# Rebasing the semaphore wait that guards reuse of the double-buffered stacked query and key tiles in a software-pipelined attention and FP8-linear block

A Trainium2 kernel in raw Bass, reviewed for correctness before it was run.

## The reference

~~~python
import numpy as np
import jax
import jax.numpy as jnp
def _softmax(x, axis=-1):
    return jax.nn.softmax(x, axis=axis)
def _gelu(x):
    return jax.nn.gelu(x, approximate=True)
def _silu(x):
    return jax.nn.silu(x)
def _sigmoid(x):
    return jax.nn.sigmoid(x)
def _layernorm(x, axis=-1, eps=1e-05):
    m = jnp.mean(x, axis=axis, keepdims=True)
    v = jnp.var(x, axis=axis, keepdims=True)
    return (x - m) / jnp.sqrt(v + eps)
def _scatter_add(tgt, idx, src, axis=0):
    return tgt.at[idx].add(src)
def _segment_sum(src, seg, n):
    return jax.ops.segment_sum(src, seg, n)
kernel_name = 'mk_seq_preln_d1_jaxref_r4_85e362'
def setup_inputs(seed: int=0):
    np.random.seed(seed)
    _w = jnp.asarray
    def _L0_attn_setup():
        import jax, jax.numpy as jnp
        import numpy as np
        B, S, D, H = (2, 512, 256, 16)
        HD = D // H
        key = jax.random.key(seed)
        ks = jax.random.split(key, 5)
        return {'x': jax.random.normal(ks[0], (B, S, D), dtype=jnp.float32), 'qkv_w': jax.random.normal(ks[1], (3 * D, D), dtype=jnp.float32) * (1.0 / np.sqrt(D)), 'qkv_b': jax.random.normal(ks[2], (3 * D,), dtype=jnp.float32) * 0.02, 'proj_w': jax.random.normal(ks[3], (D, D), dtype=jnp.float32) * (1.0 / np.sqrt(D)), 'proj_b': jax.random.normal(ks[4], (D,), dtype=jnp.float32) * 0.02}
    _L0_attn_in = _L0_attn_setup()
    def _L0_ffn_setup():
        import jax, jax.numpy as jnp
        import numpy as np
        FP8_MAX = 448.0
        key = jax.random.key(seed)
        k_x, k_w, k_b = jax.random.split(key, 3)
        B, S, IN, OUT = (4, 2048, 256, 256)
        x = jax.random.normal(k_x, (B, S, IN), dtype=jnp.float32)
        w_fp32 = jax.random.normal(k_w, (OUT, IN), dtype=jnp.float32)
        weight_fp8 = w_fp32.astype(jnp.float8_e4m3fn).astype(jnp.float32)
        bias = jax.random.normal(k_b, (OUT,), dtype=jnp.float32)
        input_scale = jnp.ones((1,), dtype=jnp.float32)
        weight_scale = jnp.ones((1,), dtype=jnp.float32)
        return {'x': x, 'weight_fp8': weight_fp8, 'bias': bias, 'input_scale': input_scale, 'weight_scale': weight_scale}
    _L0_ffn_in = _L0_ffn_setup()
    _d = {'L0_attn_x': _L0_attn_in['x'], 'L0_attn_qkv_w': _L0_attn_in['qkv_w'], 'L0_attn_qkv_b': _L0_attn_in['qkv_b'], 'L0_attn_proj_w': _L0_attn_in['proj_w'], 'L0_attn_proj_b': _L0_attn_in['proj_b'], 'L0_ffn_weight_fp8': _L0_ffn_in['weight_fp8'], 'L0_ffn_bias': _L0_ffn_in['bias'], 'L0_ffn_input_scale': _L0_ffn_in['input_scale'], 'L0_ffn_weight_scale': _L0_ffn_in['weight_scale']}
    _x0 = _d['L0_attn_x']
    _d['L0_attn_x'] = jax.random.normal(jax.random.fold_in(jax.random.key(seed), 1), (16, 512, 256), dtype=_x0.dtype)
    del _x0
    return _d
def reference(L0_attn_x, L0_attn_qkv_w, L0_attn_qkv_b, L0_attn_proj_w, L0_attn_proj_b, L0_ffn_weight_fp8, L0_ffn_bias, L0_ffn_input_scale, L0_ffn_weight_scale):
    def _L0_attn_ref(x, qkv_w, qkv_b, proj_w, proj_b):
        import jax, jax.numpy as jnp
        import numpy as np
        B, S, D, H = (2, 512, 256, 16)
        HD = D // H
        b, s, d = x.shape
        qkv = jnp.einsum('bsd,ed->bse', x, qkv_w) + qkv_b
        qkv = qkv.reshape(b, s, 3, H, HD)
        q = jnp.transpose(qkv[:, :, 0], (0, 2, 1, 3))
        k = jnp.transpose(qkv[:, :, 1], (0, 2, 1, 3))
        v = jnp.transpose(qkv[:, :, 2], (0, 2, 1, 3))
        scale = 1.0 / jnp.sqrt(jnp.asarray(HD, dtype=x.dtype))
        scores = jnp.einsum('bhqe,bhke->bhqk', q, k) * scale
        attn = jax.nn.softmax(scores, axis=-1)
        out = jnp.einsum('bhqk,bhke->bhqe', attn, v)
        out = jnp.transpose(out, (0, 2, 1, 3)).reshape(b, s, d)
        out = jnp.einsum('bsd,ed->bse', out, proj_w) + proj_b
        return out
    def _L0_ffn_ref(x, weight_fp8, bias, input_scale, weight_scale):
        import jax, jax.numpy as jnp
        import numpy as np
        FP8_MAX = 448.0
        x_q = jnp.clip(x / input_scale, -FP8_MAX, FP8_MAX)
        x_dq = x_q.astype(jnp.float8_e4m3fn).astype(x.dtype) * input_scale
        w_dq = weight_fp8 * weight_scale
        out = jnp.einsum('bsi,oi->bso', x_dq, w_dq) + bias
        return out
    x = L0_attn_x
    x = x + _L0_attn_ref(_layernorm(x, axis=-1), L0_attn_qkv_w, L0_attn_qkv_b, L0_attn_proj_w, L0_attn_proj_b)
    x = x + _L0_ffn_ref(_layernorm(x, axis=-1), L0_ffn_weight_fp8, L0_ffn_bias, L0_ffn_input_scale, L0_ffn_weight_scale)
    return x
_drawn_inputs = setup_inputs
def setup_inputs(seed=0):
    import zlib
    import numpy as np
    out = dict(_drawn_inputs(seed))
    spreads = {}
    factors = {}
    for name, (base, spread) in spreads.items():
        noise = np.random.default_rng([zlib.crc32(name.encode()), seed]).standard_normal(out[name].shape)
        drawn = base * np.exp(spread * noise) if base else spread * noise
        out[name] = jnp.asarray(drawn.astype(out[name].dtype))
    for name, factor in factors.items():
        out[name] = (out[name] * factor).astype(out[name].dtype)
    return out
~~~

## The kernel before

This version failed with a data race:

~~~text
RaceCondition: Single-core race (core 0)
WRITE(qs0) without proper synchronization with prior op READ(qs0) which is PE instruction #295, but this WRITE is only synchronized with PE instructions through #271. The current op is SDMA packets on HWDGE queue of SP (qSPDynamicHW) engines 0,1,2,3,4,5,6,7,8,9,10,11,12,13,14,15 (#84 on engine 0).
Prior Instruction I-1016 :  PE Matmult wait:S[exp_done]>=56 out=[dt.float32@ps_t_set+512:[[1024, 128], [1, 512]]] in=[dt.bfloat16@qs0_set+4608:[[8192, 99], [1, 512]], dt.bfloat16@ks0_set+4992:[[8192, 99], [1, 128]]] start_tensor_calc=True stop_tensor_calc=True tile_size=(128, 128) tile_position=(0, 0)  update:S[st_done]++1
Current Instruction I-168 :  SP DMACopy out=[dt.bfloat16@qs0_set+4096:[[8192, 16], [512, 8], [1, 512]]] in=[dt.bfloat16@parts_set+3072:[[6144, 128], [1, 1], [1, 512]]] queue=qSPDynamicHW mode=Copy oob_is_err=True cce_op=AluOpType.bypass single_packet=False ant_dge_precooked=False  update:S[stacked10]+=16
~~~

~~~python
from contextlib import ExitStack
import concourse.bass as bass
from concourse import mybir
F32 = mybir.dt.float32
BF16 = mybir.dt.bfloat16
U32 = mybir.dt.uint32
ALU = mybir.AluOpType
ACT = mybir.ActivationFunctionType
AX_X = mybir.AxisListType.X
P = 128
B, S, D, H = 16, 512, 256, 16
HD = D // H
SCALE = float(HD) ** -0.5
EPS = 1e-5
NJ = S // P
NC = D // P
HT = P // HD
NT = H // HT
Q_PARTS = [0, 0, 1, 0, 2, 1]
K_PARTS = [0, 1, 0, 2, 0, 1]
KR = HD * len(Q_PARTS)
KM = KR + 3
VW = 32
FP8_MAX = 448.0
FP8_MIN_NORMAL = 2.0 ** -6
FP8_ROUND = 1.5 * 2.0 ** 20
EXPONENT = 0x7F800000
STEPS = 32
UNITS = STEPS // 4
NSLOT = B + 3
LOOP_FROM, LOOP_TO = 4, 14
def block_kernel(nc, x, qkv_wT, qk_bT, v_bT, proj_wT, proj_b, lin_wT, lin_b, in_scale, w_scale, eye, out):
    x_d = x.rearrange("b (p j) d -> b p j d", j=NJ)
    out_d = out.rearrange("b (p j) d -> b p j d", j=NJ)
    with ExitStack() as ctx:
        def sb(name, shape, dt=F32):
            return ctx.enter_context(nc.sbuf_tensor(name, shape, dt))
        def ps(name, shape):
            return ctx.enter_context(nc.psum_tensor(name, shape, F32))
        def sem(name):
            return ctx.enter_context(nc.semaphore(name))
        wqkv = sb("wqkv", [P, NC, 3 * D])
        wproj = sb("wproj", [P, NC, D])
        wlin = sb("wlin", [P, NC, D])
        wlin_rest = sb("wlin_rest", [P, NC, D])
        wlin_p = sb("wlin_p", [P, 3, NC, D], BF16)
        b_qk = sb("b_qk", [P, 2 * NT])
        b_v = sb("b_v", [P, NT])
        b_v_rep = sb("b_v_rep", [P, NT, P])
        b_proj = sb("b_proj", [P, D])
        b_lin = sb("b_lin", [P, D])
        s_in = sb("s_in", [P, 1])
        s_w = sb("s_w", [P, 1])
        s_inv = sb("s_inv", [P, 1])
        ident = sb("ident", [P, P])
        ident_b = sb("ident_b", [P, P], BF16)
        half_neg = sb("half_neg", [P, NJ])
        xin = [sb(f"xin{i}", [P, NJ, D]) for i in range(2)]
        st1 = sb("st1", [P, NJ, 6])
        mv1 = sb("mv1", [P, NJ, 2])
        nm1 = sb("nm1", [P, NJ])
        ve1 = sb("ve1", [P, NJ])
        rs1 = sb("rs1", [P, NJ])
        xn = sb("xn", [P, NJ, D])
        xnT = sb("xnT", [P, NC, S])
        parts = sb("parts", [P, 2 * NT, 3, S], BF16)
        whole = sb("whole", [P, 2, S])
        rest = sb("rest", [P, 2, S])
        qs = [sb(f"qs{i}", [P, H, S], BF16) for i in range(2)]
        ks = [sb(f"ks{i}", [P, H, S], BF16) for i in range(2)]
        vt = [sb(f"vt{i}", [P, NJ, H, VW]) for i in range(2)]
        mx = sb("mx", [P, NT, HT * NJ])
        nmax = sb("nmax", [HT * NJ, NT, 3, P], BF16)
        nmax_r = sb("nmax_r", [HT * NJ, P])
        pt = [sb(f"pt{i}", [P, 4, 2, S]) for i in range(2)]
        ot = sb("ot", [P, S // 32, 32])
        rden = sb("rden", [P, S // 32])
        on = sb("on", [P, S // 32, 32])
        oT = sb("oT", [P, NT, S])
        xres = sb("xres", [P, NJ, D])
        h = sb("h", [P, NJ, D])
        hb = sb("hb", [P, NJ, D])
        st2 = sb("st2", [P, NJ, 6])
        mv2 = sb("mv2", [P, NJ, 2])
        nm2 = sb("nm2", [P, NJ])
        ve2 = sb("ve2", [P, NJ])
        rs2 = sb("rs2", [P, NJ])
        hn = sb("hn", [P, NJ, D])
        cr = sb("cr", [P, NJ, D])
        hq = sb("hq", [P, NJ, D], BF16)
        hqT = sb("hqT", [P, NC, S], BF16)
        y = sb("y", [P, NJ, D])
        ps_t = ps("ps_t", [P, 2, S])
        ps_s = ps("ps_s", [P, 2, 2, S])
        ps_o = ps("ps_o", [P, S])
        ps_m = ps("ps_m", [P, S])
        consts = sem("consts")
        const_v = sem("const_v")
        bias_done = sem("bias_done")
        ones = sem("ones")
        x_in = [sem(f"x_in{i}") for i in range(2)]
        xr_in = sem("xr_in")
        stacked = [[sem(f"stacked{t}{i}") for i in range(2)] for t in range(NT)]
        rows_in = [sem(f"rows_in{t}") for t in range(NT)]
        stored = sem("stored")
        met = sem("met")
        xt_done = sem("xt_done")
        qk_done = sem("qk_done")
        v_done = sem("v_done")
        s_done = sem("s_done")
        mt_done = sem("mt_done")
        st_done = sem("st_done")
        pv_done = sem("pv_done")
        proj_done = sem("proj_done")
        xq_done = sem("xq_done")
        lin_done = sem("lin_done")
        xnT_ready = sem("xnT_ready")
        part1 = sem("part1")
        whole_ready = sem("whole_ready")
        v_ready = sem("v_ready")
        exp_done = sem("exp_done")
        hqT_ready = sem("hqT_ready")
        ln1_sums = sem("ln1_sums")
        ln1_mv = sem("ln1_mv")
        ln1_ready = sem("ln1_ready")
        ln2_sums = sem("ln2_sums")
        ln2_mv = sem("ln2_mv")
        ln2_ready = sem("ln2_ready")
        max_done = sem("max_done")
        nmax_split = sem("nmax_split")
        ot_ready = sem("ot_ready")
        rden_ready = sem("rden_ready")
        on_ready = sem("on_ready")
        oT_ready = sem("oT_ready")
        h_ready = sem("h_ready")
        clipped = sem("clipped")
        pow2 = sem("pow2")
        round_c = sem("round_c")
        y_ready = sem("y_ready")
        half_set = sem("half_set")
        rs1_ready = sem("rs1_ready")
        xn_ready = sem("xn_ready")
        rest_ready = sem("rest_ready")
        part2 = sem("part2")
        part3 = sem("part3")
        res_ready = sem("res_ready")
        rs2_pow = sem("rs2_pow")
        rs2_ready = sem("rs2_ready")
        hn_ready = sem("hn_ready")
        hb_ready = sem("hb_ready")
        sum_c = sem("sum_c")
        hq_ready = sem("hq_ready")
        def past(count):
            return not isinstance(count, int) or count > 0
        def run_slots(eng, slot):
            def present(u):
                return lambda behind: 0 <= u - behind < B
            for u in range(LOOP_FROM):
                slot(u, u % 2, present(u))
            with eng.Fori(0, (LOOP_TO - LOOP_FROM) // 2) as i:
                for half in range(2):
                    slot(i * 2 + (LOOP_FROM + half), half, lambda behind: True)
            for u in range(LOOP_TO, NSLOT):
                slot(u, u % 2, present(u))
        block = ctx.enter_context(nc.Block())
        @block.sync
        def _(sp):
            sp.dma_start(xin[0][:], x_d[0]).then_inc(x_in[0], 16)
            for dst, src in ((wqkv[:], qkv_wT.rearrange("(c p) e -> p c e", p=P)),
                             (ident[:], eye), (b_qk[:], qk_bT),
                             (b_v[:], v_bT),
                             (wproj[:], proj_wT.rearrange("(c p) e -> p c e", p=P)),
                             (wlin[:], lin_wT.rearrange("(c p) e -> p c e", p=P)),
                             (b_proj[:], proj_b.partition_broadcast(P)),
                             (b_lin[:], lin_b.partition_broadcast(P)),
                             (s_in[:], in_scale.partition_broadcast(P)),
                             (s_w[:], w_scale.partition_broadcast(P))):
                sp.dma_start(dst, src).then_inc(consts, 16)
            def settled():
                sp.sem_inc(met, 1)
            def load(b, par):
                if past(b - 1):
                    sp.wait_ge(xn_ready, b - 1)
                settled()
                sp.dma_start(xin[par][:], x_d[bass.ds(b, 1)].rearrange("a p j d -> (a p) j d")).then_inc(x_in[par], 16)
            def reload(b, par):
                if past(b):
                    sp.wait_ge(h_ready, 2 * b)
                settled()
                sp.dma_start(xres[:], x_d[bass.ds(b, 1)].rearrange("a p j d -> (a p) j d")).then_inc(xr_in, 16)
            def stack(b, par, t):
                sp.wait_ge(part3, 4 * b + 2 * t + 2)
                settled()
                if past(STEPS * b + (t + 1) * STEPS // 2 - 2 * STEPS):
                    sp.wait_ge(st_done, STEPS * b + (t + 1) * STEPS // 2 - 2 * STEPS)
                settled()
                for r, (pq, pk) in enumerate(zip(Q_PARTS, K_PARTS)):
                    rows = slice(HD * r, HD * (r + 1))
                    for dst, src in ((qs, parts[:, 2 * t, pq, :]), (ks, parts[:, 2 * t + 1, pk, :])):
                        sp.dma_start(dst[par][rows, HT * t:HT * (t + 1), :], src).then_inc(stacked[t][par], 16)
            def rows(b, par, t):
                sp.wait_ge(nmax_split, 8 * b + 4 * t + 4)
                settled()
                for i in range(3):
                    sp.dma_start(qs[par][KR + i:KR + i + 1, HT * t:HT * (t + 1), :],
                                 nmax[:, t, i, :]).then_inc(rows_in[t], 16)
            def store(b, par):
                sp.wait_ge(y_ready, 2 * b + 2)
                settled()
                sp.dma_start(out_d[bass.ds(b, 1)].rearrange("a p j d -> (a p) j d"), y[:]).then_inc(stored, 16)
            def slot(u, par, present):
                if present(-1):
                    load(u + 1, 1 - par)
                if present(2):
                    rows(u - 2, par, 1)
                    reload(u - 2, par)
                if present(0):
                    stack(u, par, 0)
                if present(1):
                    rows(u - 1, 1 - par, 0)
                if present(3):
                    store(u - 3, 1 - par)
                if present(0):
                    stack(u, par, 1)
            run_slots(sp, slot)
            sp.wait_ge(stored, 16 * B)
        @block.tensor
        def _(pe):
            bank_user = [None, 0, 0]
            def take_bank(u, name, n, behind):
                last, m, b = bank_user[0], bank_user[1], u - bank_user[2]
                if last in ("transpose_x", "project_qk", "project_v"):
                    reader, value = {"transpose_x": (xnT_ready, 2 * b), "project_qk": (whole_ready, 4 * b),
                                     "project_v": (v_ready, 2 * b)}[last]
                    pe.wait_ge(reader, value + m + 1)
                elif last == "transpose_max":
                    pe.wait_ge(nmax_split, 8 * b + 4 * m + 2)
                elif last == "project_out":
                    pe.wait_ge(h_ready, 2 * b + m + 1)
                elif last == "transpose_hq":
                    pe.wait_ge(hqT_ready, b + 1)
                elif last == "linear":
                    pe.wait_ge(y_ready, 2 * b + m + 1)
                bank_user[:] = [name, n, behind]
            def transpose_x(u, c):
                take_bank(u, "transpose_x", c, 0)
                pe.wait_ge(xn_ready, u + 1)
                for j in range(NJ):
                    last = nc.tensor.transpose(ps_m[:, j * P:(j + 1) * P], xn[:, j, c * P:(c + 1) * P], ident[:])
                last.then_inc(xt_done, 1)
            def project_qk(u, n):
                take_bank(u, "project_qk", n, 0)
                if n == 0:
                    pe.wait_ge(xnT_ready, 2 * u + 2)
                first = (n % 2) * D + (n // 2) * P
                for c in range(NC):
                    last = nc.tensor.matmul(ps_m[:], wqkv[:, c, first:first + P], xnT[:, c, :],
                                            start=(c == 0), stop=(c == NC - 1))
                last.then_inc(qk_done, 1)
            def project_v(u, half):
                take_bank(u, "project_v", half, 1)
                for j in range(2):
                    tok = slice((2 * half + j) * P, (2 * half + j + 1) * P)
                    for c in range(NC):
                        last = nc.tensor.matmul(ps_m[:, j * D:(j + 1) * D], xnT[:, c, tok], wqkv[:, c, 2 * D:3 * D],
                                                start=(c == 0), stop=(c == NC - 1))
                last.then_inc(v_done, 1)
            def transpose_max(u, t, behind):
                take_bank(u, "transpose_max", t, behind)
                pe.wait_ge(max_done, STEPS * (u - behind) + (t + 1) * STEPS // 2)
                nc.tensor.transpose(ps_m[0:HT * NJ, 0:P], mx[:, t, :], ident[:]).then_inc(mt_done, 1)
            def project_out(u, half):
                take_bank(u, "project_out", half, 3)
                if half == 0:
                    pe.wait_ge(oT_ready, NT * (u - 3) + NT)
                for j in range(2):
                    tok = slice((2 * half + j) * P, (2 * half + j + 1) * P)
                    for t in range(NT):
                        last = nc.tensor.matmul(ps_m[:, j * D:(j + 1) * D], oT[:, t, tok], wproj[:, t, :],
                                                start=(t == 0), stop=(t == NT - 1))
                last.then_inc(proj_done, 1)
            def transpose_hq(u):
                take_bank(u, "transpose_hq", 0, 3)
                pe.wait_ge(hq_ready, u - 3 + 1)
                psb = ps_m[:].bitcast(BF16)
                for c in range(NC):
                    for j in range(NJ):
                        last = nc.tensor.transpose(psb[:, c * S + j * P:c * S + (j + 1) * P],
                                                   hq[:, j, c * P:(c + 1) * P], ident_b[:])
                last.then_inc(xq_done, 1)
            def linear(u, half):
                take_bank(u, "linear", half, 3)
                if half == 0:
                    pe.wait_ge(hqT_ready, u - 3 + 1)
                for j in range(2):
                    tok = slice((2 * half + j) * P, (2 * half + j + 1) * P)
                    for c in range(NC):
                        for part in range(3):
                            last = nc.tensor.matmul(ps_m[:, j * D:(j + 1) * D], hqT[:, c, tok], wlin_p[:, part, c, :],
                                                    start=(c == 0 and part == 0),
                                                    stop=(c == NC - 1 and part == 2))
                last.then_inc(lin_done, 1)
            def scores_t(b, par, s):
                n, i = s // 4, s % 4
                t, odd, kp = n // 4, n // 2 % 2, n % 2
                head = HT * t + 2 * i + odd
                if s in (0, STEPS // 2):
                    pe.wait_ge(rows_in[t], 48 * b + 48)
                for a in range(2):
                    if past(2 * STEPS * b + 2 * s + a - 1):
                        pe.wait_ge(exp_done, 2 * STEPS * b + 2 * s + a - 1)
                    keys = slice((2 * kp + a) * P, (2 * kp + a + 1) * P)
                    nc.tensor.matmul(ps_t[:, a, :], ks[par][0:KM, head, keys], qs[par][0:KM, head, :],
                                     start=True, stop=True).then_inc(st_done, 1)
            def scores(b, par, s):
                head = s // 2
                if s in (0, STEPS // 2):
                    t = s // (STEPS // 2)
                    pe.wait_ge(stacked[t][par], 96 * (b - par) + 192)
                if past(STEPS * b + s - 1):
                    pe.wait_ge(max_done, STEPS * b + s - 1)
                for a in range(2):
                    queries = slice((2 * (s % 2) + a) * P, (2 * (s % 2) + a + 1) * P)
                    last = nc.tensor.matmul(ps_s[:, s % 2, a, :], qs[par][0:KR, head, queries],
                                            ks[par][0:KR, head, :], start=True, stop=True)
                last.then_inc(s_done, 1)
            def values(b, par, n, a):
                t, odd, kp = n // 4, n // 2 % 2, n % 2
                if a == 0:
                    if n == 0:
                        pe.wait_ge(v_ready, 2 * b + 2)
                    pe.wait_ge(exp_done, 2 * (STEPS * b + 4 * n + 4))
                    if kp == 0:
                        if past(4 * b + n // 2):
                            pe.wait_ge(ot_ready, 4 * b + n // 2)
                for i in range(4):
                    head = HT * t + 2 * i + odd
                    last = nc.tensor.matmul(ps_o[32 * i:32 * i + VW, :], vt[par][:, 2 * kp + a, head, :],
                                            pt[n % 2][:, i, a, :], start=(kp == 0 and a == 0),
                                            stop=(kp == 1 and a == 1))
                if a == 1:
                    last.then_inc(pv_done, 1)
            def slot(u, par, present):
                bank_user[2] += 1
                for s in range(STEPS):
                    if present(2):
                        scores_t(u - 2, par, s)
                    if present(1):
                        scores(u - 1, 1 - par, s)
                    if s == 1 and present(2):
                        transpose_max(u, 1, 2)
                    if s in (3, 5) and present(1):
                        project_v(u, s // 2 - 1)
                    if s in (7, 9) and present(3):
                        project_out(u, s // 2 - 3)
                    if s in (11, 13) and present(0):
                        transpose_x(u, s // 2 - 5)
                    if s in (15, 17) and present(0):
                        project_qk(u, s // 2 - 7)
                    if s == 19 and present(1):
                        transpose_max(u, 0, 1)
                    if s in (21, 23) and present(0):
                        project_qk(u, s // 2 - 8)
                    if s == 25 and present(3):
                        transpose_hq(u)
                    if s in (27, 29) and present(3):
                        linear(u, s // 2 - 13)
                    if s % 2:
                        n = s // 4 - 1
                        if n >= 0 and present(2):
                            values(u - 2, par, n, s // 2 % 2)
                        if n < 0 and present(3):
                            values(u - 3, 1 - par, UNITS - 1, s // 2 % 2)
            pe.wait_ge(consts, 160)
            pe.wait_ge(const_v, 7)
            for t in range(NT):
                last = nc.tensor.matmul(ps_m[:, 0:D], b_v_rep[:, t, :], wproj[:, t, :],
                                        start=(t == 0), stop=(t == NT - 1))
            last.then_inc(bias_done, 1)
            pe.wait_ge(const_v, 8)
            run_slots(pe, slot)
        @block.scalar
        def _(act):
            def exps(b, s):
                n, i = s // 4, s % 4
                if i == 0 and past(UNITS * b + n - 1):
                    act.wait_ge(pv_done, UNITS * b + n - 1)
                for a in range(2):
                    act.wait_ge(st_done, 2 * (STEPS * b + s) + a + 1)
                    nc.scalar.activation(pt[n % 2][:, i, a, :], ps_t[:, a, :], ACT.Exp,
                                         scale=SCALE).then_inc(exp_done, 1)
            def copy_v(b, par, half):
                act.wait_ge(v_done, 2 * b + half + 1)
                if past(UNITS * (b - 1)):
                    act.wait_ge(pv_done, UNITS * (b - 1))
                nc.scalar.copy(vt[par][:, 2 * half:2 * half + 2, :, 0:HD],
                               ps_m[:].rearrange("p (j h e) -> p j h e", j=2, h=H)).then_inc(v_ready, 1)
            def copy_xnT(b, c):
                act.wait_ge(xt_done, 2 * b + c + 1)
                if past(b):
                    act.wait_ge(v_done, 2 * b)
                nc.scalar.copy(xnT[:, c, :], ps_m[:]).then_inc(xnT_ready, 1)
            def copy_qk(b, par, n):
                t, bias = n // 2, b_qk[:, (n % 2) * NT + n // 2:(n % 2) * NT + n // 2 + 1]
                act.wait_ge(qk_done, 4 * b + n + 1)
                if past(b):
                    act.wait_ge(stacked[t][1 - par], 96 * (b - 2 + par) + 192)
                nc.scalar.activation(parts[:, n, 0, :], ps_m[:], ACT.Identity, bias=bias).then_inc(part1, 1)
                if past(4 * b + n - 1):
                    act.wait_ge(rest_ready, 4 * b + n - 1)
                nc.scalar.activation(whole[:, n % 2, :], ps_m[:], ACT.Identity, bias=bias).then_inc(whole_ready, 1)
            def copy_hqT(b):
                act.wait_ge(xq_done, b + 1)
                if past(b):
                    act.wait_ge(lin_done, 2 * b)
                nc.scalar.copy(hqT[:].rearrange("p c n -> p (c n)"), ps_m[:].bitcast(BF16)).then_inc(hqT_ready, 1)
            def slot(u, par, present):
                for s in range(STEPS):
                    if present(2):
                        exps(u - 2, s)
                    if s in (4, 6) and present(1):
                        copy_v(u - 1, 1 - par, s // 2 - 2)
                    if s in (12, 14) and present(0):
                        copy_xnT(u, s // 2 - 6)
                    if s in (16, 18) and present(0):
                        copy_qk(u, par, s // 2 - 8)
                    if s in (22, 24) and present(0):
                        copy_qk(u, par, s // 2 - 9)
                    if s == 26 and present(3):
                        copy_hqT(u - 3)
            act.wait_ge(consts, 160)
            run_slots(act, slot)
        @block.vector
        def _(dve):
            dve.memset(ks[0][96:KM, :, :], 1.0).then_inc(ones, 1)
            dve.memset(ks[1][96:KM, :, :], 1.0).then_inc(ones, 1)
            dve.memset(vt[0][:], 1.0).then_inc(ones, 1)
            dve.memset(vt[1][:], 1.0).then_inc(ones, 1)
            dve.memset(half_neg[:], -0.5).then_inc(half_set, 1)
            dve.wait_ge(ones, 4)
            dve.wait_ge(consts, 160)
            dve.tensor_copy(ident_b[:], ident[:]).then_inc(const_v, 1)
            dve.reciprocal(s_inv[:], s_in[:]).then_inc(const_v, 1)
            dve.tensor_scalar(wlin_rest[:], wlin[:], s_w[:, 0:1], None, ALU.mult).then_inc(const_v, 1)
            dve.wait_ge(const_v, 3)
            dve.tensor_copy(wlin_p[:, 0], wlin_rest[:]).then_inc(const_v, 1)
            dve.wait_ge(const_v, 4)
            dve.tensor_tensor(wlin[:], wlin_rest[:], wlin_p[:, 0], ALU.subtract).then_inc(const_v, 1)
            dve.wait_ge(const_v, 5)
            dve.tensor_copy(wlin_p[:, 1], wlin[:]).then_inc(ones, 1)
            dve.wait_ge(ones, 5)
            dve.tensor_tensor(wlin_p[:, 2], wlin[:], wlin_p[:, 1], ALU.subtract).then_inc(const_v, 1)
            dve.tensor_copy(b_v_rep[:], b_v[:].unsqueeze(2).to_broadcast([P, NT, P])).then_inc(const_v, 1)
            dve.wait_ge(bias_done, 1)
            dve.tensor_tensor(b_proj[:], ps_m[:, 0:D], b_proj[:], ALU.add).then_inc(const_v, 1)
            def maxima(b, s):
                t = s // (STEPS // 2)
                if s in (0, STEPS // 2) and past(NT * (b - 1) + t + 1):
                    dve.wait_ge(mt_done, NT * (b - 1) + t + 1)
                dve.wait_ge(s_done, STEPS * b + s + 1)
                col = 2 * (s % (STEPS // 2))
                dve.tensor_reduce(mx[:, t, col:col + 2], ps_s[:, s % 2, :, :], AX_X, ALU.max).then_inc(max_done, 1)
            def ln1_sum(b, par, j):
                if j == 0:
                    dve.wait_ge(x_in[par], 8 * (b - par) + 16)
                    if past(b):
                        dve.wait_ge(xn_ready, b)
                dve.bn_stats(st1[:, j, :], xin[par][:, j, :]).then_inc(ln1_sums, 1)
            def ln1_finish(b):
                dve.wait_ge(ln1_sums, NJ * b + NJ)
                dve.sem_inc(met, 1)
                for j in range(NJ):
                    last = dve.bn_aggr(mv1[:, j, :], st1[:, j, :])
                last.then_inc(ln1_mv, 1)
                dve.wait_ge(ln1_mv, b + 1)
                dve.tensor_scalar(nm1[:], mv1[:, :, 0], -1.0, None, ALU.mult).then_inc(ln1_ready, 1)
                dve.tensor_scalar(ve1[:], mv1[:, :, 1], EPS, None, ALU.add).then_inc(ln1_ready, 1)
            def ln2_sum(b, j):
                if j == 0 and past(b):
                    dve.wait_ge(hn_ready, b)
                if j % 2 == 0:
                    dve.wait_ge(h_ready, 2 * b + j // 2 + 1)
                    dve.sem_inc(met, 1)
                dve.bn_stats(st2[:, j, :], h[:, j, :]).then_inc(ln2_sums, 1)
            def ln2_finish(b):
                dve.wait_ge(ln2_sums, NJ * b + NJ)
                dve.sem_inc(met, 1)
                for j in range(NJ):
                    last = dve.bn_aggr(mv2[:, j, :], st2[:, j, :])
                last.then_inc(ln2_mv, 1)
                dve.wait_ge(ln2_mv, b + 1)
                dve.tensor_scalar(nm2[:], mv2[:, :, 0], -1.0, None, ALU.mult).then_inc(ln2_ready, 1)
                dve.tensor_scalar(ve2[:], mv2[:, :, 1], EPS, None, ALU.add).then_inc(ln2_ready, 1)
            def split_max(b, t):
                dve.wait_ge(mt_done, NT * b + t + 1)
                if past(b):
                    dve.wait_ge(rows_in[t], 48 * b)
                mT = ps_m[0:HT * NJ, 0:P]
                dve.tensor_scalar(nmax[:, t, 0, :], mT, -1.0, None, ALU.mult).then_inc(nmax_split, 1)
                dve.wait_ge(nmax_split, 8 * b + 4 * t + 1)
                dve.scalar_tensor_tensor(out=nmax_r[:], in0=mT, scalar=-1.0, in1=nmax[:, t, 0, :],
                                         op0=ALU.mult, op1=ALU.subtract).then_inc(nmax_split, 1)
                dve.wait_ge(nmax_split, 8 * b + 4 * t + 2)
                dve.tensor_copy(nmax[:, t, 1, :], nmax_r[:]).then_inc(nmax_split, 1)
                dve.wait_ge(nmax_split, 8 * b + 4 * t + 3)
                dve.tensor_tensor(nmax[:, t, 2, :], nmax_r[:], nmax[:, t, 1, :], ALU.subtract).then_inc(nmax_split, 1)
            def out_blocks(b, g):
                dve.wait_ge(pv_done, UNITS * b + 2 * g + 2)
                if past(4 * b + g):
                    dve.wait_ge(on_ready, 4 * b + g)
                dve.transpose(ot[:].rearrange("p a c -> p (a c)"), ps_o[:]).then_inc(ot_ready, 1)
            def out_divide(b, g):
                dve.wait_ge(ot_ready, 4 * b + g + 1)
                dve.reciprocal(rden[:], ot[:, :, HD]).then_inc(rden_ready, 1)
                dve.wait_ge(rden_ready, 4 * b + g + 1)
                if g % 2 == 0 and past(NT * b + g // 2):
                    dve.wait_ge(oT_ready, NT * b + g // 2)
                half = slice(HD * (g % 2), HD * (g % 2) + HD)
                dve.tensor_tensor(on[:, :, half], ot[:, :, 0:HD], rden[:].unsqueeze(2).to_broadcast([P, S // 32, HD]),
                                  ALU.mult).then_inc(on_ready, 1)
            def out_back(b, t):
                dve.wait_ge(on_ready, 4 * b + 2 * t + 2)
                if past(b):
                    dve.wait_ge(proj_done, 2 * b)
                dve.transpose(oT[:, t, :], on[:].rearrange("p a c -> p (a c)")).then_inc(oT_ready, 1)
            def add_residual(b, half):
                dve.wait_ge(proj_done, 2 * b + half + 1)
                if half == 0:
                    dve.wait_ge(res_ready, b + 1)
                    if past(b):
                        dve.wait_ge(hb_ready, b)
                tok = slice(2 * half, 2 * half + 2)
                dve.tensor_tensor(h[:, tok, :].rearrange("p j d -> p (j d)"), ps_m[:],
                                  xres[:, tok, :].rearrange("p j d -> p (j d)"), ALU.add).then_inc(h_ready, 1)
            def clip(b):
                dve.wait_ge(hn_ready, b + 1)
                dve.tensor_scalar(hn[:], hn[:], FP8_MAX, -FP8_MAX, ALU.min, ALU.max).then_inc(clipped, 1)
            def rounding_constant(b):
                dve.wait_ge(clipped, b + 1)
                dve.tensor_scalar(cr[:].bitcast(U32), hn[:].bitcast(U32), EXPONENT, None,
                                  ALU.bitwise_and).then_inc(pow2, 1)
                dve.wait_ge(pow2, b + 1)
                dve.tensor_scalar(cr[:], cr[:], FP8_MIN_NORMAL, FP8_ROUND, ALU.max, ALU.mult).then_inc(round_c, 1)
            def finish_linear(b, half):
                dve.wait_ge(lin_done, 2 * b + half + 1)
                if half == 0:
                    dve.wait_ge(hb_ready, b + 1)
                    if past(b):
                        dve.wait_ge(stored, 16 * b)
                tok = slice(2 * half, 2 * half + 2)
                dve.scalar_tensor_tensor(out=y[:, tok, :].rearrange("p j d -> p (j d)"), in0=ps_m[:],
                                         scalar=s_in[:, 0:1], in1=hb[:, tok, :].rearrange("p j d -> p (j d)"),
                                         op0=ALU.mult, op1=ALU.add).then_inc(y_ready, 1)
            def slot(u, par, present):
                for s in range(STEPS):
                    if present(1):
                        maxima(u - 1, s)
                    if s == 2 and present(2):
                        split_max(u - 2, 1)
                    if present(3):
                        if s == 4:
                            out_blocks(u - 3, 3)
                        if s == 5:
                            out_divide(u - 3, 3)
                        if s == 6:
                            out_back(u - 3, 1)
                        if s in (8, 10):
                            add_residual(u - 3, s // 2 - 4)
                        if s in (11, 12):
                            ln2_sum(u - 3, 2 * (s - 11))
                            ln2_sum(u - 3, 2 * (s - 11) + 1)
                        if s == 13:
                            ln2_finish(u - 3)
                        if s == 18:
                            clip(u - 3)
                        if s == 19:
                            rounding_constant(u - 3)
                        if s in (28, 30):
                            finish_linear(u - 3, s // 2 - 14)
                    if present(0):
                        if s in (0, 1, 2, 3):
                            ln1_sum(u, par, s)
                        if s == 3:
                            ln1_finish(u)
                    if s == 20 and present(1):
                        split_max(u - 1, 0)
                    if present(2):
                        if s in (12, 20, 28):
                            out_blocks(u - 2, s // 8 - 1)
                        if s in (13, 21, 29):
                            out_divide(u - 2, s // 8 - 1)
                        if s == 22:
                            out_back(u - 2, 0)
            run_slots(dve, slot)
        @block.gpsimd
        def _(pool):
            def settled():
                pool.sem_inc(met, 1)
            def layernorm_x(b, par):
                pool.wait_ge(ln1_ready, 2 * b + 2)
                pool.tensor_tensor(rs1[:], ve1[:], half_neg[:], ALU.pow).then_inc(rs1_ready, 1)
                pool.wait_ge(rs1_ready, b + 1)
                if past(b):
                    pool.wait_ge(xt_done, 2 * b)
                settled()
                for j in range(NJ):
                    last = pool.tensor_scalar(xn[:, j, :], xin[par][:, j, :], nm1[:, j:j + 1], rs1[:, j:j + 1],
                                              ALU.add, ALU.mult)
                last.then_inc(xn_ready, 1)
            def add_bias(b):
                pool.wait_ge(xr_in, 16 * b + 16)
                pool.tensor_tensor(xres[:], xres[:], b_proj[:].unsqueeze(1).to_broadcast([P, NJ, D]),
                                   ALU.add).then_inc(res_ready, 1)
            def split(b, par, n):
                pool.wait_ge(whole_ready, 4 * b + n + 1)
                if past(4 * b + n - 1):
                    pool.wait_ge(part3, 4 * b + n - 1)
                pool.tensor_tensor(rest[:, n % 2, :], whole[:, n % 2, :], parts[:, n, 0, :],
                                   ALU.subtract).then_inc(rest_ready, 1)
                pool.wait_ge(rest_ready, 4 * b + n + 1)
                if past(b):
                    pool.wait_ge(stacked[n // 2][1 - par], 96 * (b - 2 + par) + 192)
                settled()
                pool.tensor_scalar(parts[:, n, 1, :], rest[:, n % 2, :], 1.0, 0.0, ALU.mult,
                                   ALU.add).then_inc(part2, 1)
                pool.wait_ge(part2, 4 * b + n + 1)
                pool.tensor_tensor(parts[:, n, 2, :], rest[:, n % 2, :], parts[:, n, 1, :],
                                   ALU.subtract).then_inc(part3, 1)
            def layernorm_h(b):
                pool.wait_ge(ln2_ready, 2 * b + 2)
                pool.tensor_tensor(rs2[:], ve2[:], half_neg[:], ALU.pow).then_inc(rs2_pow, 1)
                pool.wait_ge(rs2_pow, b + 1)
                settled()
                pool.tensor_scalar(rs2[:], rs2[:], s_inv[:, 0:1], 0.0, ALU.mult, ALU.add).then_inc(rs2_ready, 1)
                pool.wait_ge(rs2_ready, b + 1)
                settled()
                for j in range(NJ):
                    last = pool.tensor_scalar(hn[:, j, :], h[:, j, :], nm2[:, j:j + 1], rs2[:, j:j + 1],
                                              ALU.add, ALU.mult)
                last.then_inc(hn_ready, 1)
            def add_linear_bias(b):
                pool.wait_ge(h_ready, 2 * b + 2)
                if past(b):
                    pool.wait_ge(y_ready, 2 * b)
                pool.tensor_tensor(hb[:], h[:], b_lin[:].unsqueeze(1).to_broadcast([P, NJ, D]),
                                   ALU.add).then_inc(hb_ready, 1)
            def round_fp8(b):
                pool.wait_ge(round_c, b + 1)
                pool.tensor_tensor(hn[:], hn[:], cr[:], ALU.add).then_inc(sum_c, 1)
                pool.wait_ge(sum_c, b + 1)
                if past(b):
                    pool.wait_ge(xq_done, b)
                pool.tensor_tensor(hq[:], hn[:], cr[:], ALU.subtract).then_inc(hq_ready, 1)
            def slot(u, par, present):
                if present(0):
                    layernorm_x(u, par)
                if present(3):
                    add_bias(u - 3)
                    layernorm_h(u - 3)
                    add_linear_bias(u - 3)
                if present(0):
                    split(u, par, 0)
                if present(3):
                    round_fp8(u - 3)
                if present(0):
                    for n in range(1, 4):
                        split(u, par, n)
            pool.wait_ge(half_set, 1)
            pool.wait_ge(const_v, 8)
            run_slots(pool, slot)
def kernel(L0_attn_x, L0_attn_qkv_w, L0_attn_qkv_b, L0_attn_proj_w, L0_attn_proj_b,
           L0_ffn_weight_fp8, L0_ffn_bias, L0_ffn_input_scale, L0_ffn_weight_scale):
    import numpy as np
    import concourse.bacc as bacc
    from concourse.bass_utils import run_bass_kernel_spmd
    order = np.arange(2 * D).reshape(2 * NT, HT, HD).transpose(0, 2, 1).reshape(-1)
    order = np.concatenate([order, np.arange(2 * D, 3 * D)])
    a = {k: np.asarray(v) for k, v in dict(
        x=L0_attn_x, qkv_wT=np.asarray(L0_attn_qkv_w)[order].T,
        qk_bT=np.asarray(L0_attn_qkv_b)[order[:2 * D]].reshape(2 * NT, P).T,
        v_bT=np.asarray(L0_attn_qkv_b)[2 * D:].reshape(NT, P).T,
        proj_wT=np.asarray(L0_attn_proj_w).T, proj_b=L0_attn_proj_b,
        lin_wT=np.asarray(L0_ffn_weight_fp8).T, lin_b=L0_ffn_bias,
        in_scale=L0_ffn_input_scale, w_scale=L0_ffn_weight_scale,
        eye=np.eye(P, dtype=np.float32)).items()}
    nc = bacc.Bacc("TRN2", target_bir_lowering=False, num_devices=1)
    arrays = {f"in_{k}": np.ascontiguousarray(v) for k, v in a.items()}
    args = [nc.dram_tensor(k, v.shape, mybir.dt.from_np(v.dtype), kind="ExternalInput").ap()
            for k, v in arrays.items()]
    out = nc.dram_tensor("out_0", (B, S, D), F32, kind="ExternalOutput").ap()
    block_kernel(nc, *args, out)
    r = run_bass_kernel_spmd(nc, [arrays], core_ids=[0])
    return r.results[0]["out_0"]
~~~

## The change

The sync engine stacks the bf16 parts of a batch's queries and keys into `qs[par]` and `ks[par]`, the buffers that the batch two earlier used. The transposed-score matmuls now raise `st_done` twice per step, so a batch is worth `2 * STEPS` increments. The change restates the reuse wait in those units, so each half of the heads is refilled only after all transposed scores of batch `b - 2` on that half have finished. Pipeline order, layouts and arithmetic stay the same.

~~~diff
--- before.py
+++ after.py
@@ -190,10 +190,10 @@
                 sp.dma_start(xres[:], x_d[bass.ds(b, 1)].rearrange("a p j d -> (a p) j d")).then_inc(xr_in, 16)
             def stack(b, par, t):
                 sp.wait_ge(part3, 4 * b + 2 * t + 2)
                 settled()
-                if past(STEPS * b + (t + 1) * STEPS // 2 - 2 * STEPS):
-                    sp.wait_ge(st_done, STEPS * b + (t + 1) * STEPS // 2 - 2 * STEPS)
+                if past(2 * STEPS * (b - 2) + (t + 1) * STEPS):
+                    sp.wait_ge(st_done, 2 * STEPS * (b - 2) + (t + 1) * STEPS)
                 settled()
                 for r, (pq, pk) in enumerate(zip(Q_PARTS, K_PARTS)):
                     rows = slice(HD * r, HD * (r + 1))
                     for dst, src in ((qs, parts[:, 2 * t, pq, :]), (ks, parts[:, 2 * t + 1, pk, :])):
~~~

## The check

The check is the build for the chip, then a run in the instruction-level simulator with its race detector on. The run must end, and the outputs must be finite and agree with the reference within bounds. The ways it can end:

A. it passes
B. a data race: two accesses to the same memory (SBUF, PSUM or DRAM) that nothing orders, a PSUM bank conflict among them
C. a semaphore race: a wait that different increments can meet, or an increment or clear that is not ordered with a wait and can change what the wait sees
D. deadlock or hang: instructions wait on each other for ever, whether the build finds the cycle, the simulator stops, or the run times out
E. NaN or inf turns up in an output or on the way
F. wrong values: finite, but they differ from the reference by more than the check allows
G. a read of memory that was never written or still holds another tile's data, or an access out of bounds
H. the build refuses the kernel: no space, an operand or instruction that the hardware rules do not allow, or a check of the builder such as low-precision accumulation
I. the chip stops the program with an error

## The review, before the run

**Changed wait.** `scores_t` ends each of its two matmuls per step with `.then_inc(st_done, 1)`, so a batch adds 64. Half `t` covers steps 16t to 16t+15, whose heads `HT * t + 2 * i + odd` are 8t to 8t+7. The last read of that half by batch b-2 therefore brings `st_done` to 64(b-2) + 32(t+1), exactly the new value.
- For b=2, t=1 the wait is now 64; it was 32. The reported reader waits `exp_done>=56`, so it is step 28, a=1, head 9. It makes increment 58, which 64 covers.
- `scores(b-2)` also reads these buffers, but one slot earlier on the same in-order PE.
- For b=0 and b=1 the value is at most 0, and `past` drops the wait.

**Rows 96–98 of `qs`.** `rows(b, par, t)` waits only on `nmax_split`. SP has already run both `stack(b)` calls, so it has seen 64(b-2)+64 and no `scores_t(b-2)` read is outstanding. The `ks` ones rows are never rewritten. Earlier DMA writes are ordered through the PE's waits on `stacked` and `rows_in`, then `st_done`.

**Deadlock from the later wait.** In slot u, `stack(u,0)` needs PE step 15 and `part3` 4u+2 (PE step 17, ACT step 18, Pool after DVE step 19).
- PE step 16 needs `rows(u-2, par, 1)`, which SP issues before `stack(u,0)`, and `stacked[1]` of batch u-1, issued in slot u-1.
- `stack(u,1)` needs PE step 31. Nothing in slot u waits for it; its first consumer is `scores(u)` step 16 in slot u+1.
- `store(u-3)` ahead of it needs DVE step 30, which needs `store(u-4)`.
- `reload(u-2)` needs DVE step 10, fed by the previous slot's reload.

No cycle was found.

**Semaphore counts.**
- `stacked`: 12 DMAs of 16 give 192 per batch of one parity; `96 * (b - par) + 192` matches.
- `rows_in`: 48 per batch. `split_max` waits for 48b before releasing the next rows, so two batches never mix.
- `consts`: 10×16 = 160. `const_v` reaches 8.
- `x_in`, `xr_in` and `stored` each have one batch's transfer in flight; the next issue follows the consumer's wait.

**PSUM.** `ps_t`, `ps_s`, `ps_o` and `ps_m` take 2+4+1+1 = 8 banks.
- `ps_t[a]` is rewritten at `exp_done` 64b+2s+a-1, which is the previous step's read.
- `ps_s` waits for the maxima of step s-2.
- `ps_o` waits `ot_ready` 4b+n//2. Its four outputs start in different quadrants, so each start clears only its own, as the Trainium skill's PSUM page states.
- `take_bank` covers every hand-over of `ps_m` inside the slots. The state at loop entry and at the back edge is the same: `linear`, half 1, batch u-4.

**Slots after the old failure point.** The earlier run stopped in slot 2, so slot 3, the loop and the tail deserve the most suspicion.
- `h` waits `hb_ready` b.
- `hb` waits `y_ready` 2b.
- `hq` waits `xq_done` b.
- `hqT` waits `lin_done` 2b.
- `oT` waits `proj_done` 2b.
- `hn` and `cr` have no direct reuse wait. DVE has waited on `lin_done` of the previous batch, which follows `hq_ready`. `ln2_ready` carries that to Pool, even in slots 16–18 where no `split` runs.
- `vt` waits `pv_done` 8(b-1), met at PE step 3 before the copy at step 4.
- The loop covers slots 4–13, where all `present` conditions hold. The tail drains batches 11 to 15, and SP waits for 256.

**Layout and numerics.** The e-major weight order matches the `(e, head)` split in the stacking DMA. The 32×128 maxima flatten to `[8, 512]` in the same order. V's bias is folded into `b_proj`. The six part products leave errors near fp32 level, and the maximum is only a shift. The rounding constant gives a step of 2^(e-3) with a floor at 2^-6, as e4m3 needs. Occasional FP8 tie flips are the residual value risk.

**Uninitialised reads and build.** `KM` is 99, and rows 0–98 are all written. All 128 partitions of `ps_o` are written. The new expression uses the same arithmetic on the loop value as existing waits.

**Least trusted place.** The `hn`/`cr` reuse chain in the tail, because it is only transitive.

A 0.86, B 0.05, C 0.01, D 0.02, E 0.01, F 0.03, G 0.01, H 0.01, I 0.00

Forecast: A

## The result

The version passed the check.

## Why

**What the new number must cover.** `scores_t` raises `st_done` twice per step, so a batch is worth 64. Half `t` of the heads is last read at step 16t+15, which brings the count to 64(b-2) + 32(t+1). The new wait `2 * STEPS * (b - 2) + (t + 1) * STEPS` is that value.

**The earlier run shows the slip.** In its report, the write to `qs0_set+4096` with `S[stacked10]` is the first query part for half 1. The reader waits `S[exp_done]>=56` and reads `qs0_set+4608`, head 9. In batch 0 that is step 28, a = 1, whose completion is increment 58. The write belongs to batch 2, where the old expression gave 64 + 32 - 64 = 32, a count reached after step 15. The new value is 64.

**Why half 1 was hit and half 0 was not reported.** Other waits on SP already order part of the reads.
- For half 0, `sp.wait_ge(part3, 4 * b + 2 * t + 2)` leads back through Pool and ACT to `project_qk(u, 1)` at PE step 17. That follows every step of half 0 on the PE.
- For half 1, the same chain goes back to `copy_qk(u, par, 3)` at ACT step 24. ACT runs it after `exps(u-2, 24)`, which has waited for both transposed scores of step 24. Steps 25 to 31 were left uncovered in slot 2, and step 28 lies there.
- From slot 3 on, `store(u-3)` waits for `y_ready`, which DVE raises at its step 30, after `maxima(u-1, 30)` has waited for `scores(u-1)` step 30 on the PE. By reading, the old wait would then leave step 31 uncovered (not run).

So half 0's wait is implied by `part3`, and half 1's is the one that carries weight. The report ends at its first race, so it shows only the slot 2 case.

**The longer wait does not close a cycle.** `stack(u, 1)` is the last call in SP's slot and now waits for PE step 31. Up to that point the PE needs `rows(u-2, par, 1)`, `stack(u, 0)`'s predecessors and `stacked[1]` of batch u-1, all issued earlier on SP. The first user of its own data is `scores(u)` at step 16 of slot u+1.

A slip the other way, with `b - 1` for `b - 2`, would hang (not run). SP would wait in `stack(u, 0)` for `scores_t(u-1)`, which the PE runs in slot u+1. At step 0 of that slot `scores_t(u-1)` first waits for `rows_in[0]`, which `rows(u-1, 1-par, 0)` must raise, and SP issues that call behind the same `stack(u, 0)`.

**The rows 96 to 98.** `rows` has no `st_done` wait of its own. `rows(b, par, t)` runs in a later SP slot than both `stack(b)` calls, so it inherits the count of 64(b-2) + 64. Its own `nmax_split` wait gives the same order: it follows `transpose_max` of batch b, which the PE runs in slot b+1 or b+2, after every `scores_t(b-2)` of slot b.

**Later slots.** The earlier run ended before batch 2 was stacked in full, so it says little about slot 3, the loop or the tail. The passing run covers them. There `h` is held by `hb_ready`, `hb` by `y_ready`, `hq` by `xq_done` and `hqT` by `lin_done`. `cr` has no direct reuse wait; one chain that orders it is `hq_ready`, `transpose_hq`, `linear`, then DVE's wait on `lin_done`.

**Not settled.** A pass does not show which waits are needed; no run leaves one out. The reported PE numbers do count out: numbering the PE's matmuls and transposes from 1 in code order, 295 is step 28, a = 1 of slot 2, and 271 is step 24, a = 1, where the chain through ACT ends. The numerical margin is not shown.

## On a chip

The Trainium skill's ScalarE page gives a measured `Exp` error of up to 165 ULP for inputs in [1,2), and nothing shown says whether the simulator reproduces it, so values near an FP8 rounding tie may fall differently on a chip. The accuracy of the Pool engine's `ALU.pow`, used for both layer norms, rests on nothing shown. Run time on a chip is also not shown.

## The review in hindsight

The forecast was right. The deciding step was to count `st_done` in its new unit: 64 per batch, half `t` ending at 64(b-2) + 32(t+1), and then to place the reported reader at increment 58, which 64 covers and 32 does not. It also checked the other direction, that the longer wait for PE step 31 has no consumer inside the same slot.

It went on to the slots that the earlier run never reached, which was needed, since a repaired first race says nothing of a second.

The review had the numbers to say more. It noted that `part3` for half 0 leads to PE step 17, which already orders all of half 0's reads, but did not draw that the half-1 wait is the one that matters. It also did not use `store(u-3)` to see why slot 2 was the widest gap. Neither affects the forecast.

## What to carry to other kernels

When a producer starts to raise a semaphore more often per step, restate every wait on it in the new unit, and check the value against the number of the last increment that must be covered. A wait that is too small can stay hidden where another chain happens to order the same accesses, so look for the slot and the half where no such chain exists. After raising a wait, also check that nothing the producer needs is issued behind it on the waiting engine.
